# AdaLN transformer block with latent rotary attention, GELU feed-forward and top-half routing

A Trainium2 kernel in raw Bass, and a series of changes to it. Each change is traced through the code, then its result is given.

The kernel normalises and modulates `x`, projects queries, keys and values, runs causal attention over latent rotary heads, and ends with a feed-forward layer whose result is kept for the rows that a router ranks in the top half. Attention runs over `NU` = 8 units of four heads in a loop `for t in range(-2, NU)`, in which unit `t` is in its softmax, unit `t + 1` has its row maxima taken and unit `t + 2` is being prepared. Each engine has its own program: SP and ScalarE issue the loads, TensorE multiplies into the eight banks of `ps`, ScalarE, VectorE and GpSimd do the rest, and `stack[0]` and `stack[1]` alternate between units. Order between engines comes only from named semaphores, where a load adds 16 and a compute instruction adds 1. Constants are grouped by semaphore: ten loads add to `attn_in` (160) and five to `ffn_in` (80).

## The inputs

The reference program's inputs, by name, type and shape:

~~~text
L0_attn_x: float32 [2, 1024, 128]
L0_attn_c_attn_w: float32 [384, 128]
L0_attn_c_attn_b: float32 [384]
L0_attn_q2l_w: float32 [32, 8]
L0_attn_q2l_b: float32 [32]
L0_attn_kv2l_w: float32 [32, 8]
L0_attn_kv2l_b: float32 [32]
L0_attn_l2o_w: float32 [8, 32]
L0_attn_l2o_b: float32 [8]
L0_attn_wqk_w: float32 [32, 32]
L0_attn_wqk_b: float32 [32]
L0_attn_cproj_w: float32 [128, 128]
L0_attn_cproj_b: float32 [128]
L0_ffn_w_router: float32 [128]
L0_ffn_W1: float32 [128, 512]
L0_ffn_b1: float32 [512]
L0_ffn_W2: float32 [512, 128]
L0_ffn_b2: float32 [128]
L0_c: float32 [2, 128]
L0_wmod: float32 [128, 768]
~~~

## The kernel

This version passes the check below. Parts that the changes do not touch are left out, as marked.

~~~python
from contextlib import ExitStack
import numpy as np
import concourse.bass as bass
from concourse import mybir
F32 = mybir.dt.float32
F32R = mybir.dt.float32r
BF16 = mybir.dt.bfloat16
ACT = mybir.ActivationFunctionType
ALU = mybir.AluOpType
AX = mybir.AxisListType
B, T, C = 2, 1024, 128
H, HD, L = 16, 8, 32
F = 512
KEEP = T // 2
G = 4
NG = H // G
NU = B * NG
NT = T // 128
QD = B * T // 512
FT = F // 128
SR = 3 * L
CR = SR + 2
NEG = -3.0e38
MASKED = -1.0e30
EPS = 1e-5
CHUNKS = [(q, k, max(0, 128 * k - 512 * q), 512 - max(0, 128 * k - 512 * q))
          for q in range(2) for k in range(4 * (q + 1))]
NC = len(CHUNKS)
DIAG = [n for n, (q, k, _, _) in enumerate(CHUNKS) if 128 * k >= 512 * q]
LAST = [3, NC - 1]
MAXES = [(j, i, part) for j in range(G) for i in range(NT) for part in range(1 + (i >= 4))]
NM = len(MAXES)
RING = 3
LAG = 2
def spread(n):
    steps = list(range(1, NC - 1))
    total, out, done, at = sum(CHUNKS[s][3] for s in steps), [[] for _ in range(NC)], 0, 0
    for s in steps:
        at += CHUNKS[s][3]
        upto = round(n * at / total)
        out[s] = list(range(done, upto))
        done = upto
    return out
MAX_STEPS = spread(NM)
PROJ = [(0, 0, 0), (0, 0, 1), (0, 1, 0), (0, 1, 1), (1, 0, 0), (1, 0, 1), (1, 1, 0), (1, 1, 1)]
PROJ_STEP = [0, 1, 2, 3, 5, 6, 7, 8]
WQK_STEP = [4, 6]
ROPE_STEP = {2: (0, 0), 4: (0, 1), 7: (1, 0), 9: (1, 1)}
KH_STEP = [8, 10]
KL_STEP = [9, 11]
def adaln_block(nc, d, out):
    with ExitStack() as ctx:
        def sb(name, shape, dt=F32):
            return ctx.enter_context(nc.sbuf_tensor(name, shape, dt))
        def sem(name):
            return ctx.enter_context(nc.semaphore(name))
        xs = sb("xs", [128, B * NT, C])
        ident = sb("ident", [128, 128])
        identb = sb("identb", [128, 128], BF16)
        maskb = sb("maskb", [128, 128], BF16)
        ones = sb("ones", [128, 128])
        cosT = sb("cosT", [128, T])
# ... lines 63 to 70 left out
        kvrep = sb("kvrep", [L, 128])
        kvb = sb("kvb", [L, 1])
        blockd = sb("blockd", [128, 128])
        tri = sb("tri", [128, 128])
        wrb = sb("wrb", [128, 128])
        bvb = sb("bvb", [128, C])
        w1 = sb("w1", [128, F])
        w2g = sb("w2g", [128, B, FT, C])
        woT = sb("woT", [128, B, C])
        bc = sb("bc", [128, 6, B, C])
# ... lines 81 to 104 left out
        with ExitStack() as shared:
            stack = [shared.enter_context(nc.sbuf_tensor(f"stack{p}", [128, 2, G, T], F32R))
# ... lines 107 to 132 left out
        ps = ctx.enter_context(nc.psum_tensor("ps", [128, 8, 512], F32))
        E = [ps[:, 0:2, :], ps[:, 2:4, :]]
        M = [ps[:, 4, :], ps[:, 5, :]]
        O = ps[:, 6, :]
        X = ps[:, 7, :]
        x_in = [sem(f"x_in{i}") for i in range(QD)]
        mod_in, qkv_in, attn_in, ffn_in, const_in = (sem(n) for n in (
            "mod_in", "qkv_in", "attn_in", "ffn_in", "const_in"))
        memsets = sem("memsets")
        silu_e, silu_done, mod_mm, mod_done = (sem(n) for n in ("silu_e", "silu_done", "mod_mm", "mod_done"))
# ... lines 143 to 167 left out
        scol_done, gt_done, rank_mm, sig_done, fin_done, out_done = (sem(n) for n in (
            "scol_done", "gt_done", "rank_mm", "sig_done", "fin_done", "out_done"))
        scratch = nc.dram_tensor("q8_scratch", [128, 4, B * T], F32, kind="Internal").ap()
        block = ctx.enter_context(nc.Block())
        CA, SA, CB, SBC, GA, GAO, GB, GBC, GBS, GB2 = range(10)
        ROWS = [GA, GAO, GB, GBC, GBS, GB2]
        BQ, BK, QB, QRB, KB, KRB, WB, LOB, CPB, B2 = range(10)
        B1 = 10
        @block.sync
        def _(sp):
            xd = d["x"].rearrange("b (t p) c -> p (b t) c", p=128)
            for i in range(QD):
                sp.dma_start(xs[:, 4 * i:4 * i + 4, :], xd[:, 4 * i:4 * i + 4, :]).then_inc(x_in[i], 16)
                if i == 0:
                    sp.dma_start(ident[:], d["ident"]).then_inc(const_in, 16)
            sp.dma_start(cosT[:], d["cos"]).then_inc(attn_in, 16)
            sp.dma_start(sinT[:], d["sin"]).then_inc(attn_in, 16)
            for dst, name in ((w1[:], "w1"), (w2g[:, 0], "w2"), (w2g[:, 1], "w2"), (wrb[:], "wr"), (tri[:], "tri")):
                sp.dma_start(dst, d[name]).then_inc(ffn_in, 16)
            for b in range(B):
                sp.wait_ge(qkH_done, 4 * (b + 1))
                sp.wait_ge(qkL_done, 4 * (b + 1))
                sp.dma_start(scratch[:, :, b * T:(b + 1) * T],
                             q8[:, :, b * T:(b + 1) * T].bitcast(F32)).then_inc(q8_out[b], 16)
            def load_s8(u):
                b, g = (u // NG, u % NG)
                for s, part in enumerate((0, 1, 0)):
                    src = scratch[g * 32:(g + 1) * 32, part::2, b * T:(b + 1) * T]
                    sp.dma_start(s8[s * 32:(s + 1) * 32, :, :].bitcast(F32), src).then_inc(s8_in, 16)
            for t in range(-2, NU):
                par = t % 2
                if t == -2:
                    sp.wait_ge(q8_out[0], 16)
                    load_s8(0)
                if 0 <= t + 1 < NU:
# ... lines 203 to 224 left out
                    sp.wait_ge(nmT_done, t + 2)
                    for hl in range(2):
                        row = stack[1 - par][SR + hl:SR + hl + 1, 0, :, :].bitcast(F32)
                        sp.dma_start(row.rearrange("o j (i n) -> o (j i) n", n=128),
                                     nmT[hl * 32:(hl + 1) * 32, :]).then_inc(row_in, 16)
            od = out.rearrange("b (t p) c -> p (b t) c", p=128)
            for i in range(QD):
                sp.wait_ge(fin_done, 4 * (i + 1))
                sp.dma_start(od[:, 4 * i:4 * i + 4, :], fin[:, 4 * i:4 * i + 4, :]).then_inc(out_done, 16)
            sp.wait_ge(out_done, 16 * QD)
        @block.scalar
        def _(act):
            for dst, name in ((cT[:], "cT"), (wmod, "wmod"), (cols[:], "cols")):
                act.dma_start(dst, d[name]).then_inc(mod_in, 16)
            for dst, name in ((wqkvT, "wqkvT"), (bvb[:], "bv"), (wraw, "wlat")):
                act.dma_start(dst, d[name]).then_inc(qkv_in, 16)
            for dst, name in ((wqk[:], "wqk"), (cpT[:], "cpT"), (l2oT[:], "l2oT"), (kvrep[:], "kvrep"),
                              (kvb[:], "kvb"), (blockd[:], "blockd"), (identb[:], "identb"), (maskb[:], "maskb")):
                act.dma_start(dst, d[name]).then_inc(attn_in, 16)
            act.wait_ge(mod_in, 48)
            nc.scalar.activation(sig[:, 0:B], cT[:], ACT.Exp, scale=-1.0).then_inc(silu_e, 1)
            act.wait_ge(memsets, 1)
            for i in range(QD):
                act.wait_ge(stats, 4 * (i + 1))
                nc.scalar.activation(std[:, 4 * i:4 * i + 4], mv[:, 4 * i:4 * i + 4, 1], ACT.Sqrt,
                                     bias=epsc[:, 0:1]).then_inc(std_done, 1)
            def qk_high(i, a):
                act.wait_ge(qk_mm, 2 * i + a + 1)
                nc.scalar.activation(q8[:, 2 * a, 512 * i:512 * i + 512], ps[:, 2 + a, :], ACT.Identity,
                                     bias=cols[:, BQ + a:BQ + a + 1]).then_inc(qkH_done, 1)
            act.wait_ge(gates_done, 4)
            for i in range(QD):
                b = i // 2
                act.wait_ge(zn_tr, i + 1)
                nc.scalar.activation(hT[:, 512 * i:512 * i + 512], ps[:, i % 2, :], ACT.Identity,
# ... lines 260 to 269 left out
            def projected(t, n):
                a, half, rot = PROJ[n]
                u = t + 2
                act.wait_ge(proj_mm, 8 * u + n + 1)
                if a == 0 and u > 0:
                    act.wait_ge(kH_done, 2 * u - 1 + half)
                    act.wait_ge(kL_done, 2 * u - 1 + half)
                if a == 1:
                    act.wait_ge(wqk_mm, 2 * u + half + 1)
                bias = cols[:, QB + 2 * a + rot:QB + 2 * a + rot + 1]
                nc.scalar.activation(rope[:, rot, 512 * half:512 * half + 512], X, ACT.Identity,
                                     bias=bias).then_inc(proj_ev, 1)
            def q_high(t, half):
                u = t + 2
                act.wait_ge(wqk_mm, 2 * u + half + 1)
                for j in range(G):
                    if u >= 1:
                        act.wait_ge(head_in[j], 48 * u)
                nc.scalar.activation(parts[:, 0, 512 * half:512 * half + 512], X, ACT.Identity,
                                     bias=bqk[:, 0:1]).then_inc(qH_done, 1)
            def k_high(t, half):
                u = t + 2
                act.wait_ge(rope_done, 4 * u + 2 + half + 1)
                if u >= 1:
                    for j in range(G):
                        act.wait_ge(head_in[j], 48 * u)
                nc.scalar.copy(parts[:, 2, 512 * half:512 * half + 512],
                               rope[:, 0, 512 * half:512 * half + 512]).then_inc(kH_done, 1)
            def exps(t, c, pair):
                q, k, off, w = CHUNKS[c]
                act.wait_ge(score_mm, 2 * NC * t + 2 * c + pair + 1)
                if NC * t + c >= RING:
                    act.wait_ge(pv_mm, NC * t + c - RING + 1)
                nc.scalar.activation(probs[:, c % RING, 2 * pair:2 * pair + 2, 0:w], E[pair][:, :, 0:w],
                                     ACT.Exp).then_inc(exp_done, 1)
            def o_copy(t, q):
                act.wait_ge(pv_mm, NC * t + LAST[q] + 1)
                nc.scalar.copy(oT[:, t, 512 * q:512 * q + 512], O).then_inc(o_done, 1)
            act.wait_ge(attn_in, 160)
            for t in range(-2, NU):
                for c in range(NC):
                    if t >= 0:
                        exps(t, c, 0)
                        if c == LAST[0] + LAG + 1:
                            o_copy(t, 0)
                        exps(t, c, 1)
                    if t + 2 < NU:
                        if c in WQK_STEP:
                            q_high(t, WQK_STEP.index(c))
                        if c in PROJ_STEP:
                            projected(t, PROJ_STEP.index(c))
                        if c in KH_STEP:
                            k_high(t, KH_STEP.index(c))
                    if c == NC - 1 and 0 <= t + 1 < NU:
                        act.wait_ge(nm_tr, t + 2)
                        if t >= 0:
# ... lines 326 to 329 left out
            def part_a(i):
                s = i % 2
                act.wait_ge(tr2, i + 1)
                if i >= 2:
                    act.wait_ge(x1_mm, i - 1)
                nc.scalar.copy(yT[:, s, :], ps[:, 4, :]).then_inc(yT_done, 1)
                act.wait_ge(stats2, 4 * (i + 1))
                nc.scalar.activation(std[:, 4 * i:4 * i + 4], mv[:, 4 * i:4 * i + 4, 1], ACT.Sqrt,
                                     bias=epsc[:, 0:1]).then_inc(std2, 1)
# ... lines 339 to 351 left out
            def weights(b):
                act.wait_ge(scol_done, b + 1)
                nc.scalar.activation(sig[:, NT * b:NT * b + NT], scol[:, NT * b:NT * b + NT],
                                     ACT.Sigmoid).then_inc(sig_done, 1)
            part_a(0)
            part_a(1)
            part_b(0)
            part_a(2)
            part_b(1)
            weights(0)
            part_a(3)
            part_b(2)
            part_b(3)
            weights(1)
        @block.gpsimd
        def _(pool):
            pool.wait_ge(zn_done, QD)
            pool.wait_ge(bc_done, 3)
            for b in range(B):
                nc.gpsimd.tensor_tensor(xs[:, NT * b:NT * b + NT, :], xs[:, NT * b:NT * b + NT, :],
                                        bc[:, 1, b:b + 1, :].to_broadcast([128, NT, C]), ALU.add).then_inc(xadd_done, 1)
            pool.wait_ge(ffn_in, 80)
            for b in range(B):
                nc.gpsimd.tensor_tensor(w2g[:, b], w2g[:, b], bc[:, 2, b:b + 1, :].to_broadcast([128, FT, C]),
                                        ALU.mult).then_inc(w2g_done, 1)
            steps = [0]
            def rotate(t, a, half):
                u = t + 2
                n = 512 * half
                for rot, table in ((0, cosT), (1, sinT)):
                    pool.wait_ge(proj_ev, 8 * u + PROJ.index((a, half, rot)) + 1)
                    r = rope[:, rot, n:n + 512]
                    nc.gpsimd.tensor_tensor(r, r, table[:, n:n + 512], ALU.mult).then_inc(rope_step, 1)
                    steps[0] += 1
                pool.wait_ge(rope_step, steps[0])
                nc.gpsimd.tensor_tensor(rope[:, 0, n:n + 512], rope[:, 0, n:n + 512], rope[:, 1, n:n + 512],
                                        ALU.add).then_inc(rope_done, 1)
            def k_low(t, half):
                u = t + 2
                pool.wait_ge(kH_done, 2 * u + half + 1)
                n = slice(512 * half, 512 * half + 512)
                nc.gpsimd.tensor_tensor(parts[:, 3, n], rope[:, 0, n], parts[:, 2, n].bitcast(F32),
                                        ALU.subtract).then_inc(kL_done, 1)
            pool.wait_ge(attn_in, 160)
            for t in range(-2, NU):
                for c in range(NC):
                    if t >= 0 and c in DIAG:
                        pool.wait_ge(exp_done, 2 * NC * t + 2 * c + 2)
                        p = probs[:, c % RING, :, 0:128]
                        nc.gpsimd.affine_select(out=p, in_=p, compare_op=ALU.is_ge, fill=0.0, base=0,
                                                pattern=[[0, G], [1, 128]], channel_multiplier=-1).then_inc(sel_done, 1)
                    if t + 2 < NU:
                        if c in ROPE_STEP:
                            rotate(t, *ROPE_STEP[c])
                        if c in KL_STEP:
                            k_low(t, KL_STEP.index(c))
            for i in range(QD):
                b = i // 2
                q = slice(4 * i, 4 * i + 4)
                pool.wait_ge(z2_done, i + 1)
                nc.gpsimd.tensor_tensor(res[:, q, :], z2[:, q, :], bc[:, 3, b:b + 1, :].to_broadcast([128, 4, C]),
                                        ALU.mult).then_inc(res_step, 1)
                pool.wait_ge(res_step, 2 * i + 1)
                nc.gpsimd.tensor_tensor(res[:, q, :], res[:, q, :], xs[:, q, :], ALU.add).then_inc(res_step, 1)
                pool.wait_ge(res_step, 2 * i + 2)
                nc.gpsimd.tensor_tensor(res[:, q, :], res[:, q, :], bc[:, 4, b:b + 1, :].to_broadcast([128, 4, C]),
                                        ALU.add).then_inc(res_done, 1)
        @block.vector
        def _(dve):
            chain = [0]
            def then(ins):
                chain[0] += 1
                ins.then_inc(dve_step, 1)
                dve.wait_ge(dve_step, chain[0])
# ... lines 426 to 433 left out
            def norm_stats(i, done):
                for n in range(4 * i, 4 * i + 4):
                    ins = nc.vector.bn_stats(bst[:, n, :], xs[:, n, :])
                then(ins)
                for n in range(4 * i, 4 * i + 4):
                    nc.vector.bn_aggr(mv[:, n, :], bst[:, n, :]).then_inc(done, 1)
            def normalise(i, dst, src_std, out_sem):
                dve.wait_ge(src_std, i + 1)
                then(nc.vector.reciprocal(rstd[:, 4 * i:4 * i + 4], std[:, 4 * i:4 * i + 4]))
                for n in range(4 * i, 4 * i + 4):
                    ins = nc.vector.tensor_scalar(dst[:, n, :], xs[:, n, :], mv[:, n, 0:1], rstd[:, n:n + 1],
                                                  ALU.subtract, ALU.mult)
                ins.then_inc(out_sem, 1)
            for i in range(QD):
                dve.wait_ge(x_in[i], 16)
                norm_stats(i, stats)
                if i == 1:
                    dve.wait_ge(silu_e, 1)
                    then(nc.vector.tensor_scalar(sig[:, 2:4], sig[:, 0:2], 1.0, None, ALU.add))
                    then(nc.vector.reciprocal(sig[:, 4:6], sig[:, 2:4]))
                    nc.vector.tensor_tensor(sig[:, 6:8], sig[:, 4:6], cT[:], ALU.mult).then_inc(silu_done, 1)
                if i >= 1:
                    normalise(i - 1, zn, std_done, zn_done)
# ... lines 457 to 463 left out
            then(nc.vector.tensor_copy(modc[:].rearrange("p k b -> p (k b)"), ps[:, 6, 0:12]))
            nc.vector.tensor_scalar(gate[:, CA, :], modc[:, 1, :], 1.0, None, ALU.add).then_inc(gates_done, 1)
            nc.vector.tensor_copy(gate[:, SA, :], modc[:, 0, :]).then_inc(gates_done, 1)
            nc.vector.tensor_scalar(gate[:, CB, :], modc[:, 4, :], 1.0, None, ALU.add).then_inc(gates_done, 1)
            nc.vector.tensor_copy(gate[:, SBC, :], modc[:, 3, :]).then_inc(gates_done, 1)
            def qk_low(i, a):
                dve.wait_ge(qkH_done, 2 * i + a + 1)
                n = slice(512 * i, 512 * i + 512)
                nc.vector.scalar_tensor_tensor(out=q8[:, 2 * a + 1, n], in0=ps[:, 2 + a, :],
                                               scalar=cols[:, BQ + a:BQ + a + 1], in1=q8[:, 2 * a, n].bitcast(F32),
                                               op0=ALU.add, op1=ALU.subtract).then_inc(qkL_done, 1)
            def v_copy(i):
                dve.wait_ge(v_mm, i + 1)
                nc.vector.tensor_tensor(vnat[:, 4 * i:4 * i + 4, :], ps[:, 4, :].rearrange("p (t c) -> p t c", c=C),
                                        bvb[:].rearrange("p (o c) -> p o c", o=1).to_broadcast([128, 4, C]),
                                        ALU.add).then_inc(v_done, 1)
            for i in range(QD):
                qk_low(i, 0)
                qk_low(i, 1)
                v_copy(i)
            for src, dst in ((2, GA), (5, GB)):
                g = modc[:, src, :]
                then(nc.vector.tensor_scalar(sig[:, 8:10], g, 0.25, None, ALU.max))
                then(nc.vector.scalar_tensor_tensor(out=sig[:, 10:12], in0=g, scalar=-1.0, in1=sig[:, 8:10],
                                                    op0=ALU.mult, op1=ALU.max))
                then(nc.vector.tensor_scalar(sig[:, 12:14], g, 0.0, 2.0, ALU.is_ge, ALU.mult))
                then(nc.vector.scalar_tensor_tensor(out=gate[:, dst, :], in0=sig[:, 12:14], scalar=-1.0,
                                                    in1=sig[:, 10:12], op0=ALU.add, op1=ALU.mult))
            then(nc.vector.tensor_tensor(gate[:, GBC, :], gate[:, GB, :], gate[:, CB, :], ALU.mult))
            then(nc.vector.tensor_tensor(gate[:, GBS, :], gate[:, GB, :], gate[:, SBC, :], ALU.mult))
            then(nc.vector.tensor_scalar(gate[:, GB2, :], gate[:, GB, :], cols[:, B2:B2 + 1], None, ALU.mult))
            dve.wait_ge(m8_mm, 1)
            nc.vector.tensor_tensor(m8[:], ps[:, 5, 0:128], blockd[:], ALU.mult).then_inc(m8_done, 1)
            dve.wait_ge(yb_mm, 1)
            nc.vector.tensor_tensor(yb[:, 0:1], ps[:, 6, 128:129], cols[:, LOB:LOB + 1], ALU.add).then_inc(yb_done, 1)
            dve.wait_ge(yb_mm, 2)
            then(nc.vector.tensor_tensor(yb[:, 1:2], ps[:, 6, 256:257], cols[:, CPB:CPB + 1], ALU.add))
            then(nc.vector.tensor_scalar(gate[:, GAO, :], gate[:, GA, :], yb[:, 1:2], None, ALU.mult))
            dve.wait_ge(const_in, 16)
            for r, which in enumerate(ROWS):
                for b in range(B):
                    ins = nc.vector.tensor_scalar(diag[:, r, b, :], ident[:], gate[:, which, b:b + 1], None, ALU.mult)
            ins.then_inc(diag_done, 1)
            dve.wait_ge(wo_mm, 1)
            dve.wait_ge(bc_done, 3)
            for b in range(B):
                ins = nc.vector.tensor_tensor(woT[:, b, :], ps[:, 4, 0:128], bc[:, 0, b, :], ALU.mult)
            ins.then_inc(wo_done, 1)
            dve.wait_ge(attn_in, 160)
            then(nc.vector.tensor_scalar(wqk[:], wqk[:], float(L) ** -0.5, None, ALU.mult))
            nc.vector.tensor_scalar(bqk[:], cols[:, WB:WB + 1], float(L) ** -0.5, None, ALU.mult).then_inc(wo_done, 1)
            for b in range(B):
                dve.wait_ge(q8_out[b], 16)
            nc.vector.memset(stack[1][SR:CR, 1, :, :].bitcast(F32), 1.0).then_inc(memsets, 1)
            def q_low(t, half):
                u = t + 2
                dve.wait_ge(qH_done, 2 * u + half + 1)
                n = slice(512 * half, 512 * half + 512)
                nc.vector.scalar_tensor_tensor(out=parts[:, 1, n], in0=X, scalar=bqk[:, 0:1],
                                               in1=parts[:, 0, n].bitcast(F32), op0=ALU.add,
                                               op1=ALU.subtract).then_inc(qL_done, 1)
            def row_max(t, m):
                j, i, part = MAXES[m]
                v = t + 1
                w = 512 if i >= 4 and part == 0 else 128 * (i + 1) - 512 * part
                dve.wait_ge(max_mm, NM * v + m + 1)
                nc.vector.tensor_reduce(pm[v % 2][:, j, i, part:part + 1], M[m % 2][:, 0:w], AX.X,
                                        ALU.max).then_inc(max_done, 1)
# ... lines 532 to 558 left out
            def part_a(i):
# ... lines 560 to 565 left out
                nc.vector.tensor_tensor(ynat[:, s].rearrange("p t (h e) -> p (t h) e", e=HD), o[:, :, 0:HD],
                                        recd[:, s, :].rearrange("p (n o) -> p n o", o=1).to_broadcast([128, 64, HD]),
                                        ALU.mult).then_inc(ynat_done, 1)
                dve.wait_ge(x1_mm, i + 1)
                dve.wait_ge(xadd_done, B)
# ... lines 571 to 575 left out
            def part_b(i):
                b = i // 2
                dve.wait_ge(f2_mm, i + 1)
                nc.vector.tensor_tensor(proc[:, 4 * i:4 * i + 4, :], ps[:, 5, :].rearrange("p (t c) -> p t c", c=C),
                                        bc[:, 5, b:b + 1, :].to_broadcast([128, 4, C]), ALU.add).then_inc(proc_done, 1)
            def rank(b):
                S = srow[:, T * b:T * b + T]
# ... lines 583 to 586 left out
                sm = smask.rearrange("p (t n) -> p t n", n=128)
                then(nc.vector.tensor_tensor(sm, S3, ident[:].rearrange("p (o n) -> p o n", o=1).to_broadcast(
                    [128, NT, 128]), ALU.mult))
                nc.vector.tensor_reduce(scol[:, NT * b:NT * b + NT], sm, AX.X, ALU.add).then_inc(scol_done, 1)
                dve.wait_ge(scol_done, b + 1)
                if b:
                    dve.wait_ge(gt_done, 22 * b)
                for j in range(NT):
                    blk = slice(128 * j, 128 * (j + 1))
                    ins = nc.vector.scalar_tensor_tensor(out=eqm[:, blk], in0=S[:, blk], scalar=scol[:, NT * b + j:NT * b + j + 1],
                                                         in1=tri[:], op0=ALU.is_equal, op1=ALU.mult)
                then(ins)
                for j in range(NT):
                    sj = scol[:, NT * b + j:NT * b + j + 1]
                    gj, blk = before[j], slice(128 * j, 128 * (j + 1))
                    if j:
                        nc.vector.tensor_scalar(gj[:, 0:128 * j], S[:, 0:128 * j], sj, None, ALU.is_lt).then_inc(gt_done, 1)
                    if j < NT - 1:
                        nc.vector.tensor_scalar(gj[:, 128 * (j + 1):], S[:, 128 * (j + 1):], sj, None,
                                                ALU.is_le).then_inc(gt_done, 1)
                    nc.vector.scalar_tensor_tensor(out=gj[:, blk], in0=S[:, blk], scalar=sj, in1=eqm[:, blk],
                                                   op0=ALU.is_lt, op1=ALU.add).then_inc(gt_done, 1)
            def finish(b):
                dve.wait_ge(rank_mm, b + 1)
                dve.wait_ge(sig_done, b + 1)
                n = slice(NT * b, NT * b + NT)
                then(nc.vector.scalar_tensor_tensor(out=wsel[:, n], in0=ps[:, 6, 0:NT], scalar=float(KEEP),
                                                    in1=sig[:, n], op0=ALU.is_lt, op1=ALU.mult))
                for t in range(NT * b, NT * b + NT):
                    if t % 4 == 0:
                        dve.wait_ge(proc_done, t // 4 + 1)
                        dve.wait_ge(res_done, t // 4 + 1)
                    nc.vector.scalar_tensor_tensor(out=fin[:, t, :], in0=proc[:, t, :], scalar=wsel[:, t:t + 1],
                                                   in1=res[:, t, :], op0=ALU.mult, op1=ALU.add).then_inc(fin_done, 1)
            part_a(0)
            part_a(1)
# ... lines 623 to 633 left out
        def _(pe):
            mm = nc.tensor.matmul
            def transposes(i):
                pe.wait_ge(zn_done, i + 1)
                if i >= 2:
                    pe.wait_ge(hT_done, i - 1)
                for n in range(4):
                    ins = nc.tensor.transpose(ps[:, i % 2, 128 * n:128 * n + 128], zn[:, 4 * i + n, :], ident[:])
                ins.then_inc(zn_tr, 1)
            pe.wait_ge(const_in, 16)
# ... lines 644 to 649 left out
            pe.wait_ge(qkv_in, 48)
            for i in range(QD):
                if i + 1 < QD:
                    transposes(i + 1)
                n5 = slice(512 * i, 512 * i + 512)
                pe.wait_ge(hT_done, i + 1)
                for a in range(2):
                    if i:
                        pe.wait_ge(qkL_done, 2 * i - 1 + a)
                    mm(ps[:, 2 + a, :], wqkvT[:, 128 * a:128 * a + 128], hT[:, n5], start=True,
                       stop=True).then_inc(qk_mm, 1)
                if i:
                    pe.wait_ge(v_done, i)
                for n in range(4):
                    ins = mm(ps[:, 4, 128 * n:128 * n + 128], hT[:, 512 * i + 128 * n:512 * i + 128 * n + 128],
                             wqkvT[:, 256:384], start=True, stop=True)
                ins.then_inc(v_mm, 1)
            pe.wait_ge(attn_in, 160)
            mm(ps[:, 5, 0:128], l2oT[:], kvrep[:], start=True, stop=True).then_inc(m8_mm, 1)
            pe.wait_ge(gates_done, 1)
            mm(ps[:, 6, 128:129], l2oT[:], kvb[:], start=True, stop=True).then_inc(yb_mm, 1)
            pe.wait_ge(yb_done, 1)
            mm(ps[:, 6, 256:257], cpT[:], yb[:, 0:1], start=True, stop=True).then_inc(yb_mm, 1)
            pe.wait_ge(m8_done, 1)
            pe.wait_ge(v_done, QD)
            mm(ps[:, 4, 0:128], m8[:], cpT[:], start=True, stop=True).then_inc(wo_mm, 1)
            pe.wait_ge(memsets, 2)
            pe.wait_ge(diag_done, 1)
            flat = diag.rearrange("p r b c -> p (r b c)")
            for n in range(3):
                mm(ps[:, 5 + n, :], ones[:], flat[:, 512 * n:512 * n + 512], start=True, stop=True).then_inc(bc_mm, 1)
            pe.wait_ge(bc_done, 3)
            pe.wait_ge(wo_done, 2)
            pe.wait_ge(wsplit_done, 2)
            pe.wait_ge(memsets, 8)
            def x_free(u, last):
                kind, n = last
                if kind == "proj":
                    pe.wait_ge(proj_ev, 8 * u + n + 1)
                elif kind == "wqk":
                    pe.wait_ge(qH_done, 2 * u + n + 1)
                    pe.wait_ge(qL_done, 2 * u + n + 1)
                else:
                    pe.wait_ge(nmT_done, u + 1)
            def project(t, n):
                a, half, rot = PROJ[n]
                u = t + 2
                if n == 0:
                    pe.wait_ge(s8_in, 48 * (u + 1))
                mm(X, wsplit[:, 2 * a + rot, :], s8[:, a, 512 * half:512 * half + 512], start=True,
                   stop=True).then_inc(proj_mm, 1)
            def map_q(t, half):
                u = t + 2
                pe.wait_ge(rope_done, 4 * u + half + 1)
                mm(X, wqk[:], rope[:, 0, 512 * half:512 * half + 512], start=True, stop=True).then_inc(wqk_mm, 1)
            def max_scores(t, m):
# ... lines 706 to 718 left out
                if diagonal:
                    ins = mm(bank[:, w - 128:w], identb[:], maskb[:], start=False, stop=True)
                ins.then_inc(max_mm, 1)
            def scores(t, c, pair):
                q, k, off, w = CHUNKS[c]
                st = stack[t % 2]
                if NC * t + c >= 1:
                    pe.wait_ge(exp_done, 2 * NC * t + 2 * (c - 1) + pair + 1)
                for n in range(2):
                    j = 2 * pair + n
                    ins = mm(E[pair][:, n, 0:w], st[0:CR, 1, j, 128 * k:128 * k + 128],
                             st[0:CR, 0, j, 512 * q + off:512 * q + 512], start=True, stop=True)
                ins.then_inc(score_mm, 1)
            def values(t, c):
                q, k, off, w = CHUNKS[c]
                if c in DIAG:
                    pe.wait_ge(sel_done, len(DIAG) * t + DIAG.index(c) + 1)
                else:
                    pe.wait_ge(exp_done, 2 * NC * t + 2 * c + 2)
                if k == 0 and 2 * t + q > 0:
                    pe.wait_ge(o_done, 2 * t + q)
                for j in range(G):
                    ins = mm(O[32 * j:32 * j + 32, off:512], vu[t % 2][:, k, j, :], probs[:, c % RING, j, 0:w],
                             start=(k == 0), stop=(c in LAST), skip_group_check=True)
                ins.then_inc(pv_mm, 1)
            for t in range(-2, NU):
                softmax, maxima, prep = t >= 0, 0 <= t + 1 < NU, t + 2 < NU
                last = ("max", t) if t >= 0 else ("proj", 7) if t == -1 else None
                last_unit = t if t >= 0 else 0
                if softmax:
# ... lines 749 to 774 left out
                if maxima:
# ... lines 776 to 779 left out
                    nc.tensor.transpose(ps[0:64, 7, 0:128], nms[:].bitcast(F32).rearrange("p s n -> p (s n)"),
                                        ident[:]).then_inc(nm_tr, 1)
                if softmax:
                    values(t, NC - 1)
            def part_a(i, f1s, f2s):
# ... lines 785 to 789 left out
                for n in range(4):
                    for g in range(NG):
                        n0 = 512 * (i % 2) + 128 * n
                        ins = nc.tensor.transpose(ps[:, n, 128 * g:128 * g + 128], oT[:, NG * b + g, n0:n0 + 128],
                                                  ident[:])
                ins.then_inc(tr1, 1)
                pe.wait_ge(ynat_done, i + 1)
                if i:
                    pe.wait_ge(yT_done, i)
                for n in range(4):
                    ins = nc.tensor.transpose(ps[:, 4, 128 * n:128 * n + 128], ynat[:, s, n, :], ident[:])
                ins.then_inc(tr2, 1)
                pe.wait_ge(yT_done, i + 1)
# ... lines 803 to 807 left out
                    ins = mm(ps[:, 5, 128 * n:128 * n + 128], yT[:, s, 128 * n:128 * n + 128], woT[:, b, :],
                             start=True, stop=True)
                ins.then_inc(x1_mm, 1)
            def part_b(i, tr1s):
                b, s = i // 2, i % 2
                pe.wait_ge(z2_done, i + 1)
                if i:
                    pe.wait_ge(h2T_done, i)
                if i == 2:
                    pe.wait_ge(fin_done, 1)
                for n in range(4):
                    ins = nc.tensor.transpose(ps[:, 6, 128 * n:128 * n + 128], z2[:, 4 * i + n, :], ident[:])
                ins.then_inc(tr3, 1)
                n5 = slice(512 * i, 512 * i + 512)
                pe.wait_ge(h2T_done, i + 1)
                if i:
                    pe.wait_ge(srow_done, i)
                pe.wait_ge(ffn_in, 80)
                mm(ps[:, 7, :], wrb[:], h2T[:, n5], start=True, stop=True).then_inc(sc_mm, 1)
                pe.wait_ge(ynat_done, tr1s)
                for f in range(FT):
                    if i:
                        pe.wait_ge(gelu_done, FT * (i - 1) + f + 1)
                    mm(ps[:, f, :], w1[:, 128 * f:128 * f + 128], h2T[:, n5], start=True,
                       stop=True).then_inc(f1_mm, 1)
                pe.wait_ge(gelu_done, FT * (i + 1))
                pe.wait_ge(w2g_done, B)
                pe.wait_ge(x1_done, tr1s)
                if i:
                    pe.wait_ge(proc_done, i)
                for n in range(4):
                    for f in range(FT):
                        ins = mm(ps[:, 5, 128 * n:128 * n + 128], actT[:, s, f, 128 * n:128 * n + 128],
                                 w2g[:, b, f, :], start=(f == 0), stop=(f == FT - 1))
                ins.then_inc(f2_mm, 1)
            def rank(b):
                pe.wait_ge(gt_done, 22 * (b + 1))
                pe.wait_ge(h2T_done, 2 * (b + 1))
                for i in range(NT):
                    for j in range(NT):
                        ins = mm(ps[:, 6, i:i + 1], before[j][:, 128 * i:128 * i + 128], onesb[:, 0:1],
                                 start=(j == 0), stop=(j == NT - 1))
                ins.then_inc(rank_mm, 1)
# ... lines 851 to 860 left out
def lay_out(i):
    f = {k: np.asarray(v) for k, v in i.items()}
    cols = np.zeros((128, 16), np.float32)
    wc, bcn = f["L0_attn_c_attn_w"], f["L0_attn_c_attn_b"]
    swap = np.arange(L) ^ 1
    cols[:, 0], cols[:, 1] = bcn[0:C], bcn[C:2 * C]
    cols[:, 2] = np.tile(f["L0_attn_q2l_b"], G)
    cols[:, 3] = np.tile(f["L0_attn_q2l_b"][swap], G)
    cols[:, 4] = np.tile(f["L0_attn_kv2l_b"], G)
    cols[:, 5] = np.tile(f["L0_attn_kv2l_b"][swap], G)
    cols[:, 6] = np.tile(f["L0_attn_wqk_b"], G)
    cols[:, 7] = np.tile(f["L0_attn_l2o_b"], H)
    cols[:, 8] = f["L0_attn_cproj_b"]
    cols[:, 9] = f["L0_ffn_b2"]
    cols[:, 10:10 + FT] = f["L0_ffn_b1"].reshape(FT, 128).T
    wlat = np.zeros((3, G, HD, 4, G, L), np.float32)
    wqk = np.zeros((G, L, G, L), np.float32)
    for j in range(G):
        for k, w in enumerate((f["L0_attn_q2l_w"], f["L0_attn_q2l_w"][swap],
                               f["L0_attn_kv2l_w"], f["L0_attn_kv2l_w"][swap])):
            wlat[:, j, :, k, j, :] = w.T
        wqk[j, :, j, :] = f["L0_attn_wqk_w"].T
    inv = (np.float32(1.0) / np.float32(10000.0) ** (np.arange(0, L, 2, dtype=np.float32) / np.float32(L)))
    ang = np.repeat(np.outer(np.arange(T, dtype=np.float32), inv.astype(np.float32)), 2, axis=1).astype(np.float32)
    sign = np.where(np.arange(L) % 2 == 0, -1.0, 1.0)
    cos = np.tile(np.cos(ang.astype(np.float64)).T, (G, 1)).astype(np.float32)
    sin = np.tile((np.sin(ang.astype(np.float64)) * sign).T, (G, 1)).astype(np.float32)
    import ml_dtypes
    at = np.arange(128)
    return {
        "x": f["L0_attn_x"], "ident": np.eye(128, dtype=np.float32), "identb": np.eye(128).astype(ml_dtypes.bfloat16),
        "maskb": np.where(at[None, :] > at[:, None], MASKED, 0.0).astype(ml_dtypes.bfloat16),
        "tri": (at[None, :] > at[:, None]).astype(np.float32),
        "blockd": (at[None, :] // HD == at[:, None] // HD).astype(np.float32),
        "cos": cos, "sin": sin, "cT": f["L0_c"].T, "wmod": f["L0_wmod"], "cols": cols,
        "wqkvT": wc.T, "bv": np.broadcast_to(bcn[2 * C:], (128, C)), "wlat": wlat.reshape(SR, 4, 128),
        "wqk": wqk.reshape(128, 128), "cpT": f["L0_attn_cproj_w"].T,
        "l2oT": np.tile(f["L0_attn_l2o_w"].T, (1, H)), "kvrep": np.tile(f["L0_attn_kv2l_w"], (1, H)),
        "kvb": f["L0_attn_kv2l_b"].reshape(L, 1), "w1": f["L0_ffn_W1"],
        "w2": f["L0_ffn_W2"].reshape(FT, 128, C).transpose(1, 0, 2),
        "wr": np.broadcast_to(f["L0_ffn_w_router"][:, None], (C, 128)),
    }
def kernel(**inputs):
    import concourse.bacc as bacc
    from concourse.bass_utils import run_bass_kernel_spmd
    nc = bacc.Bacc("TRN2", target_bir_lowering=False, num_devices=1)
    arrays, d = {}, {}
    for name, a in lay_out(inputs).items():
        a = np.ascontiguousarray(a)
        arrays[f"in_{name}"] = a
        d[name] = nc.dram_tensor(f"in_{name}", a.shape, mybir.dt.from_np(a.dtype), kind="ExternalInput").ap()
    out = nc.dram_tensor("out_x", (B, T, C), F32, kind="ExternalOutput").ap()
# ... lines 913 to 916 left out
~~~

## The check

Each version is built for the chip and then run in the instruction-level simulator with its race detector on. The run must end, and the outputs must be finite and agree with the reference within bounds. A version can fail by a data race (a PSUM bank conflict among them), a semaphore race, a deadlock, NaN or inf, wrong values, a read of memory that it has not written, or a refusal by the build. The simulator fills memory that was never written with NaN and refuses most reads of bytes that still belong to an earlier tile.

## Change 1, to the kernel above

~~~diff
--- before.py
+++ after.py
@@ -664,7 +664,7 @@
                     ins = mm(ps[:, 4, 128 * n:128 * n + 128], hT[:, 512 * i + 128 * n:512 * i + 128 * n + 128],
                              wqkvT[:, 256:384], start=True, stop=True)
                 ins.then_inc(v_mm, 1)
-            pe.wait_ge(attn_in, 160)
+            pe.wait_ge(attn_in, 144)
             mm(ps[:, 5, 0:128], l2oT[:], kvrep[:], start=True, stop=True).then_inc(m8_mm, 1)
             pe.wait_ge(gates_done, 1)
             mm(ps[:, 6, 128:129], l2oT[:], kvb[:], start=True, stop=True).then_inc(yb_mm, 1)
~~~

TensorE's wait on `attn_in`, ahead of the matmul into `ps[:, 5, 0:128]`, goes from 160 to 144. Two things are to be checked: whether `l2oT`, `kvrep`, `kvb` and `cpT` have landed in full when TensorE first reads each, and whether TensorE's later reads of `identb` and `maskb` are ordered behind their loads.

Ten loads add to `attn_in`: `cosT` and `sinT` on SP, then `wqk`, `cpT`, `l2oT`, `kvrep`, `kvb`, `blockd`, `identb`, `maskb` on the ScalarE queue, 160 in all. Their rows number 128 or 32, multiples of 16, so each load runs on 16 engines that add 1 apiece when their share lands. Fourteen engines done with all ten give 140, and two engines done with two loads each give 4. That meets 144, yet `l2oT` is third of the eight on its queue, so two engines may not have delivered their rows of it. The next line, `mm(ps[:, 5, 0:128], l2oT[:], kvrep[:], start=True, stop=True)`, reads them. VectorE's read of `blockd` leans on the same wait through `m8_mm`.

`max_scores` is defined below `pe.wait_ge(wo_done, 2)`. The second `wo_done` add comes from the `bqk` multiply, which follows `dve.wait_ge(attn_in, 160)`, so the reads of `identb` and `maskb` stay ordered. The fault is earlier: the wait for 144 can be met with any one load's worth of counts missing, a semaphore race.

Verdict: it fails with a semaphore race.

Result: the version failed with a semaphore race.

~~~text
SemaphoreRace: PE (I-3137) waits for semaphore $106 attn_in >= 144, which can be met by SP (I-57) (incremented it to 16), SP (I-58) (incremented it to 32), Activation (I-280) (incremented it to 48), Activation (I-281) (incremented it to 64), Activation (I-282) (incremented it to 80), Activation (I-283) (incremented it to 96), Activation (I-284) (incremented it to 112), Activation (I-285) (incremented it to 128), Activation (I-286) (incremented it to 144) and also by SP (I-58) (incremented it to 32), Activation (I-280) (incremented it to 48), Activation (I-281) (incremented it to 64), Activation (I-282) (incremented it to 80), Activation (I-283) (incremented it to 96), Activation (I-284) (incremented it to 112), Activation (I-285) (incremented it to 128), Activation (I-286) (incremented it to 144), Activation (I-287) (incremented it to 160): on hardware the wait may pass after either.
~~~

## Change 2, to the kernel above

~~~diff
--- before.py
+++ after.py
@@ -182,7 +182,7 @@
                     sp.dma_start(ident[:], d["ident"]).then_inc(const_in, 16)
             sp.dma_start(cosT[:], d["cos"]).then_inc(attn_in, 16)
             sp.dma_start(sinT[:], d["sin"]).then_inc(attn_in, 16)
-            for dst, name in ((w1[:], "w1"), (w2g[:, 0], "w2"), (w2g[:, 1], "w2"), (wrb[:], "wr"), (tri[:], "tri")):
+            for dst, name in ((w1[:], "w1"), (w2g[:, 0], "w2"), (w2g[:, 1], "w2"), (wrb[:], "wr")):
                 sp.dma_start(dst, d[name]).then_inc(ffn_in, 16)
             for b in range(B):
                 sp.wait_ge(qkH_done, 4 * (b + 1))
@@ -239,7 +239,7 @@
             for dst, name in ((wqkvT, "wqkvT"), (bvb[:], "bv"), (wraw, "wlat")):
                 act.dma_start(dst, d[name]).then_inc(qkv_in, 16)
             for dst, name in ((wqk[:], "wqk"), (cpT[:], "cpT"), (l2oT[:], "l2oT"), (kvrep[:], "kvrep"),
-                              (kvb[:], "kvb"), (blockd[:], "blockd"), (identb[:], "identb"), (maskb[:], "maskb")):
+                              (kvb[:], "kvb"), (blockd[:], "blockd"), (tri[:], "tri")):
                 act.dma_start(dst, d[name]).then_inc(attn_in, 16)
             act.wait_ge(mod_in, 48)
             nc.scalar.activation(sig[:, 0:B], cT[:], ACT.Exp, scale=-1.0).then_inc(silu_e, 1)
@@ -305,7 +305,7 @@
             def o_copy(t, q):
                 act.wait_ge(pv_mm, NC * t + LAST[q] + 1)
                 nc.scalar.copy(oT[:, t, 512 * q:512 * q + 512], O).then_inc(o_done, 1)
-            act.wait_ge(attn_in, 160)
+            act.wait_ge(attn_in, 144)
             for t in range(-2, NU):
                 for c in range(NC):
                     if t >= 0:
@@ -370,7 +370,7 @@
             for b in range(B):
                 nc.gpsimd.tensor_tensor(xs[:, NT * b:NT * b + NT, :], xs[:, NT * b:NT * b + NT, :],
                                         bc[:, 1, b:b + 1, :].to_broadcast([128, NT, C]), ALU.add).then_inc(xadd_done, 1)
-            pool.wait_ge(ffn_in, 80)
+            pool.wait_ge(ffn_in, 64)
             for b in range(B):
                 nc.gpsimd.tensor_tensor(w2g[:, b], w2g[:, b], bc[:, 2, b:b + 1, :].to_broadcast([128, FT, C]),
                                         ALU.mult).then_inc(w2g_done, 1)
@@ -392,7 +392,7 @@
                 n = slice(512 * half, 512 * half + 512)
                 nc.gpsimd.tensor_tensor(parts[:, 3, n], rope[:, 0, n], parts[:, 2, n].bitcast(F32),
                                         ALU.subtract).then_inc(kL_done, 1)
-            pool.wait_ge(attn_in, 160)
+            pool.wait_ge(attn_in, 144)
             for t in range(-2, NU):
                 for c in range(NC):
                     if t >= 0 and c in DIAG:
@@ -509,7 +509,9 @@
             for b in range(B):
                 ins = nc.vector.tensor_tensor(woT[:, b, :], ps[:, 4, 0:128], bc[:, 0, b, :], ALU.mult)
             ins.then_inc(wo_done, 1)
-            dve.wait_ge(attn_in, 160)
+            dve.wait_ge(attn_in, 144)
+            nc.vector.tensor_copy(identb[:], ident[:]).then_inc(memsets, 1)
+            nc.vector.tensor_scalar(maskb[:], tri[:], MASKED, None, ALU.mult).then_inc(memsets, 1)
             then(nc.vector.tensor_scalar(wqk[:], wqk[:], float(L) ** -0.5, None, ALU.mult))
             nc.vector.tensor_scalar(bqk[:], cols[:, WB:WB + 1], float(L) ** -0.5, None, ALU.mult).then_inc(wo_done, 1)
             for b in range(B):
@@ -664,7 +666,7 @@
                     ins = mm(ps[:, 4, 128 * n:128 * n + 128], hT[:, 512 * i + 128 * n:512 * i + 128 * n + 128],
                              wqkvT[:, 256:384], start=True, stop=True)
                 ins.then_inc(v_mm, 1)
-            pe.wait_ge(attn_in, 160)
+            pe.wait_ge(attn_in, 144)
             mm(ps[:, 5, 0:128], l2oT[:], kvrep[:], start=True, stop=True).then_inc(m8_mm, 1)
             pe.wait_ge(gates_done, 1)
             mm(ps[:, 6, 128:129], l2oT[:], kvb[:], start=True, stop=True).then_inc(yb_mm, 1)
@@ -681,7 +683,7 @@
             pe.wait_ge(bc_done, 3)
             pe.wait_ge(wo_done, 2)
             pe.wait_ge(wsplit_done, 2)
-            pe.wait_ge(memsets, 8)
+            pe.wait_ge(memsets, 10)
             def x_free(u, last):
                 kind, n = last
                 if kind == "proj":
@@ -822,7 +824,7 @@
                 pe.wait_ge(h2T_done, i + 1)
                 if i:
                     pe.wait_ge(srow_done, i)
-                pe.wait_ge(ffn_in, 80)
+                pe.wait_ge(ffn_in, 64)
                 mm(ps[:, 7, :], wrb[:], h2T[:, n5], start=True, stop=True).then_inc(sc_mm, 1)
                 pe.wait_ge(ynat_done, tr1s)
                 for f in range(FT):
@@ -885,11 +887,9 @@
     sign = np.where(np.arange(L) % 2 == 0, -1.0, 1.0)
     cos = np.tile(np.cos(ang.astype(np.float64)).T, (G, 1)).astype(np.float32)
     sin = np.tile((np.sin(ang.astype(np.float64)) * sign).T, (G, 1)).astype(np.float32)
-    import ml_dtypes
     at = np.arange(128)
     return {
-        "x": f["L0_attn_x"], "ident": np.eye(128, dtype=np.float32), "identb": np.eye(128).astype(ml_dtypes.bfloat16),
-        "maskb": np.where(at[None, :] > at[:, None], MASKED, 0.0).astype(ml_dtypes.bfloat16),
+        "x": f["L0_attn_x"], "ident": np.eye(128, dtype=np.float32),
         "tri": (at[None, :] > at[:, None]).astype(np.float32),
         "blockd": (at[None, :] // HD == at[:, None] // HD).astype(np.float32),
         "cos": cos, "sin": sin, "cT": f["L0_c"].T, "wmod": f["L0_wmod"], "cols": cols,
~~~

VectorE now builds `identb` and `maskb` from `ident` and `tri` instead of their being loaded, `tri` moves to the `attn_in` loads, and several waits get new counts. Two things are to be checked: whether every wait on `attn_in` and `ffn_in` equals the total its remaining loads add, and whether TensorE's wait on `memsets` covers both new writes and all earlier ones.

`attn_in` now takes `cosT` and `sinT` from SP and seven loads from ScalarE: `wqk`, `cpT`, `l2oT`, `kvrep`, `kvb`, `blockd`, `tri`. That is 9 × 16 = 144, and the waits on ScalarE, GpSimd, VectorE and TensorE all read 144. `ffn_in` takes `w1`, two `w2g` halves and `wrb`, 4 × 16 = 64, and the waits on GpSimd and in TensorE's `part_b` read 64. Each wait is the full total, so it passes only when every load of its group has landed.

VectorE reads `ident` below `dve.wait_ge(const_in, 16)` and `tri` below `dve.wait_ge(attn_in, 144)`. Its writes of `identb` and `maskb` each add 1 to `memsets`, ahead of the fill of `stack[1][SR:CR, 1, :, :]`. Two adds join and TensorE's wait rises by two, from 8 to 10, so the earlier adds stay under it and the new ones come in with them. TensorE's `pe.wait_ge(wo_done, 2)` also needs the `bqk` multiply, which follows both writes in VectorE's FIFO. `max_scores` is defined below both waits.

Verdict: it passes the check.

Result: the version passed the check.

## Change 3, on top of change 2

~~~diff
--- before.py
+++ after.py
@@ -683,7 +683,7 @@
             pe.wait_ge(bc_done, 3)
             pe.wait_ge(wo_done, 2)
             pe.wait_ge(wsplit_done, 2)
-            pe.wait_ge(memsets, 10)
+            pe.wait_ge(memsets, 8)
             def x_free(u, last):
                 kind, n = last
                 if kind == "proj":
~~~

TensorE's wait on `memsets` ahead of the attention loop goes from 10 to 8, while VectorE still adds its two increments for `identb` and `maskb`. Two things are to be checked: whether the writes of `identb` and `maskb` are ordered before `max_scores` reads them, and whether the fill of `stack[1][SR:CR, 1, :, :]` is ordered before TensorE reads those rows.

VectorE writes `identb`, then `maskb`, then scales `wqk`, then computes `bqk`, which makes the second add to `wo_done`; the multiply into `woT` made the first. TensorE's `pe.wait_ge(wo_done, 2)` stands above the lowered wait, and `max_scores` is defined below it. The PSUM page of the Trainium skill gives VectorE's queue as a strict FIFO with increments on completion, so `wo_done` at 2 means that both writes are done, without help from `memsets`. The adds to `memsets` that are printed are all VectorE's, made in its order, so the wait for 8 cannot be met by different sets of them.

The fill of `stack[1][SR:CR, 1, :, :]` comes after `bqk`, so `wo_done` does not cover it. Unit 1 is the first to use `stack[1]`: its maxima are taken at `t = 0`, and `scores` takes `stack[t % 2]` at `t = 1`. Much earlier, at `t = -2`, bank `X` goes from `map_q` half 0 (step 4) to projection 4 (step 5). For that, the `wqk` branch of `x_free` waits `qL_done` at 2·0 + 0 + 1 = 1. `q_low` follows the fill in VectorE's FIFO, so TensorE is behind the fill well before it reads those rows.

Verdict: it passes the check.

Result: the version passed the check.
